# A change to a kernel

A Trainium2 kernel in raw Bass. Each change is traced through the code before it is run; then its result is given, and at the end why.

## The inputs

The reference program's inputs, by name, type and shape:

~~~text
x: float32 [16, 512, 128]
adj: float32 [512, 512]
L0_gnn_Wg0: float32 [128, 128]
L0_gnn_bg0: float32 [128]
L0_gnn_Wg1: float32 [128, 128]
L0_gnn_bg1: float32 [128]
L0_gnn_Wih: float32 [4, 512, 128]
L0_gnn_Whh: float32 [4, 512, 128]
L0_gnn_bih: float32 [4, 512]
L0_gnn_bhh: float32 [4, 512]
L1_gnn_alpha_train: float32 [512]
L1_gnn_w: float32 [128, 128]
L1_gnn_d: float32 [128]
L1_gnn_fc_in_w: float32 [128, 128]
L1_gnn_fc_in_b: float32 [128]
L2_gnn_W1: float32 [128, 128]
L2_gnn_b1: float32 [128]
L2_gnn_W2: float32 [128, 128]
L2_gnn_b2: float32 [128]
L3_gnn_W_lin: float32 [128, 128]
L3_gnn_W_val: float32 [128, 128]
L3_gnn_a: float32 [4, 32]
L3_gnn_W_out: float32 [128, 128]
L3_gnn_src: int32 [256]
L3_gnn_dst: int32 [256]
~~~

## The kernel

This version passes the check below. Parts that the changes do not touch are left out, as marked.

~~~python
from contextlib import ExitStack
from math import comb
import concourse.bass as bass
from concourse import mybir
F32 = mybir.dt.float32
I32 = mybir.dt.int32
ALU = mybir.AluOpType
ACT = mybir.ActivationFunctionType
AX = mybir.AxisListType
ds = bass.ds
P = 128
N = 512
C = N // P
B = 16
D = 128
TINY = 1e-30
HOUSE = N - 2
class Link:
    def __init__(self, eng, sem, lag=0):
        self.eng, self.sem, self.lag, self.n = eng, sem, lag, 0
    def __call__(self, ins):
        self.n += 1
        ins.then_inc(self.sem, 1)
        if self.n > self.lag:
            self.eng.wait_ge(self.sem, self.n - self.lag)
    def start(self, ins):
        self.n += 1
        ins.then_inc(self.sem, 1)
    def wait(self, back=0):
        self.eng.wait_ge(self.sem, self.n - back)
    def flush(self):
        self.eng.wait_ge(self.sem, self.n)
    def now(self, ins):
        self.n += 1
        ins.then_inc(self.sem, 1)
        self.flush()
    def restart(self):
        self.eng.sem_clear(self.sem)
        self.n = 0
def magnitude(dve, out, x):
    return dve.scalar_tensor_tensor(out=out, in0=x, scalar=-1.0, in1=x, op0=ALU.mult, op1=ALU.max)
def take(eng, sem, n=1):
    eng.wait_ge(sem, n)
    eng.sem_inc(sem, -n)
def allocators(nc, ctx):
    def sb(name, shape, dt=F32):
        return ctx.enter_context(nc.sbuf_tensor(name, shape, dt))
    def ps(name, shape, dt=F32):
        return ctx.enter_context(nc.psum_tensor(name, shape, dt))
    def sem(name):
        return ctx.enter_context(nc.semaphore(name))
    return sb, ps, sem
def laplacian(nc, k, adj, x, ins):
    with ExitStack() as ctx:
# ... lines 55 to 71 left out
        def _(sp):
# ... lines 73 to 75 left out
            def get(to, name, view):
                sp.dma_start(to, view(ins[name])).then_inc(k.weights_loaded, 16)
# ... lines 78 to 91 left out
            for i, name in enumerate(("L0_gnn_bg0", "L0_gnn_bg1", "L2_gnn_b2")):
                get(k.rows[:, i, :], name, lambda w: w.rearrange("(o r) -> o r", o=1))
            get(k.alpha[:], "L1_gnn_alpha_train", lambda w: w.rearrange("(o n) -> o n", o=1).broadcast_to([P, N]))
            for i, name in enumerate(("L3_gnn_src", "L3_gnn_dst")):
                get(k.edge_row[:, i, :], name, lambda w: w.rearrange("(o e) -> o e", o=1).broadcast_to([P, E]))
        @block.gpsimd
        def _(pool):
            link = Link(pool, pool_link)
            link(pool.memset(k.ones[:], 1.0))
            pool.affine_select(out=k.ident[:], in_=k.ones[:], compare_op=ALU.is_equal, fill=0.0, base=0,
                               pattern=[[-1, P]], channel_multiplier=1).then_inc(consts, 1)
            pool.iota(k.iota[:], pattern=[[1, N]], base=0, channel_multiplier=0,
                      allow_small_or_imprecise_dtypes=True).then_inc(consts, 1)
            pool.iota(k.node[:], pattern=[[P, C]], base=0, channel_multiplier=1,
                      allow_small_or_imprecise_dtypes=True).then_inc(consts, 1)
# ... lines 107 to 122 left out
        def _(act):
            act.wait_ge(deg_ready, 1)
            act.activation(sums[:, 5, :], sums[:, 4, :], ACT.Sqrt).then_inc(root_ready, 1)
        @block.vector
        def _(dve):
# ... lines 128 to 130 left out
            dve.wait_ge(consts, 3)
            link(dve.tensor_reduce(rows, k.adj[:], AX.X, ALU.add))
            for c in range(C):
                link(dve.tensor_tensor(dsel[:, c, :], k.adj[:, c, c * P:(c + 1) * P], k.ident[:], ALU.mult))
            link(dve.tensor_reduce(diag, dsel[:], AX.X, ALU.add))
            for c in range(C):
                dve.wait_ge(turn_ready, c + 1)
                dve.tensor_copy(k.adj_t[:, c, :], turned[:, c % 2, :]).then_inc(turn_used, 1)
            dve.wait_ge(turn_used, C)
            link(dve.tensor_reduce(cols, k.adj_t[:], AX.X, ALU.add))
            link(dve.tensor_tensor(deg, rows, cols, ALU.add))
            link(dve.tensor_tensor(deg, deg, diag, ALU.subtract))
# ... lines 143 to 146 left out
            dve.wait_ge(root_ready, 1)
            link(dve.reciprocal(inv, root))
            link(dve.tensor_tensor(inv, inv, deg, ALU.mult))
            link(dve.tensor_tensor(root, root, inv, ALU.add))
            link(dve.tensor_scalar(root, root, 0.5, None, ALU.mult))
            link(dve.reciprocal(inv, root))
            link(dve.tensor_tensor(inv, inv, good, ALU.mult))
            for c in range(C):
                dve.tensor_scalar(dsel[:, c, :], k.ident[:], inv[:, c:c + 1], None, ALU.mult).then_inc(diag_ready, 1)
            link(dve.tensor_tensor(k.neg[:], k.adj[:], k.adj_t[:], ALU.add))
            link(dve.tensor_scalar(tmp, good, -1.0, 1.0, ALU.mult, ALU.add))
            link(dve.tensor_scalar(inv, inv, 0.5, None, ALU.mult))
            dve.wait_ge(row_ready, 1)
            for c in range(C):
                link(dve.scalar_tensor_tensor(out=k.neg[:, c, :], in0=k.neg[:, c, :], scalar=inv[:, c:c + 1],
                                              in1=dinv_row[:], op0=ALU.mult, op1=ALU.mult))
            for c in range(C):
                here = k.neg[:, c, c * P:(c + 1) * P]
                link(dve.scalar_tensor_tensor(out=here, in0=k.ident[:], scalar=tmp[:, c:c + 1], in1=here,
                                              op0=ALU.mult, op1=ALU.add))
NB = 32
DELTA = 2.0 ** -50
HOSTS = range(3, 16)
WEIGHT_LOADS = 23
HALF = (slice(0, N // 2), slice(N // 2, N))
def tridiagonal(nc, k):
    with ExitStack() as ctx:
        sb, ps, sem = allocators(nc, ctx)
        BF16 = mybir.dt.bfloat16
        F16 = mybir.dt.float16
        PARTS = 3
        HALVES = 2
        A = sb("A", [P, C, N])
        parts = sb("A_parts", [P, HALVES, C, N], F16)
        row_size = sb("row_size", [P, C])
        scale = sb("scale", [P, 2], I32)
        largest = sb("largest", [P, 2])
        below = sb("below", [P, C, N])
        first = sb("first", [P, C, N])
        vwv = sb("vwv", [P, C, NB + 3, 4])
        x_parts = sb("x_parts", [P, C, PARTS], BF16)
        x_rest = sb("x_rest", [P, C])
        prod = sb("prod_x", [P, C, 2 * NB])
        xx = sb("xx", [P, 2, C])
        on_pairs = sb("x_on_pairs", [P, C, 2 * NB])
        on_pairs_sum = sb("x_on_pairs_sum", [P, 2 * NB + 4])
        ae_terms = sb("ae_terms", [P, C, 5])
        xx_sum = sb("xx_sum", [P, 2])
        prod_e = sb("prod_e", [P, C, 2 * NB + 1])
        corr_ae = sb("corr_ae", [P, 2, C])
        v_y_ae = sb("v_y_ae", [P, 2, C, PARTS + 1])
        y = sb("y", [P, C])
        vt_half = sb("vt_half", [P, C])
# ... lines 200 to 203 left out
        pp_sum = sb("pp_sum", [P, 2])
        sc = sb("sc", [P, 8])
        root = sb("root", [P, 1])
        tiny = sb("tiny", [P, 1])
# ... lines 208 to 224 left out
        graph_free = sem("graph_free")
        product = ps("product", [P, C, PARTS])
        totals = ps("totals", [P, 4])
        set_up = sem("set_up")
        dve_did = sem("tri_dve_did")
# ... lines 230 to 232 left out
        row_ready = sem("row_ready2")
        product_ready = sem("product_ready")
        dot_ready = sem("dot_ready")
        root_ready = sem("root_ready2")
        e_ready = sem("e_ready")
        column_ready = sem("column_ready")
        vt_ready = sem("vt_ready")
        half_ready = sem("half_ready")
        turned_ready = sem("turned_ready")
        sides_ready = sem("sides_ready")
        change_ready = sem("change_ready")
        cast_ready = sem("cast_ready")
        panel_kept = sem("panel_kept")
        pool_link = sem("tri_pool_link")
        scaled_ready = sem("x_scaled_ready")
        side_ready = sem("side_ready")
        x0_ready = sem("x0_ready")
        parts_ready = sem("x_parts_ready")
        newest_ready = sem("newest_ready")
        size_ready = sem("size_ready")
        largest_ready = sem("largest_ready")
        block = ctx.enter_context(nc.Block())
        q, q2, sgn, inv_nb, tau, k2, half_alpha = (sc[:, i:i + 1] for i in range(7))
        v1, v2 = totals[:, 0:1], totals[:, 1:2]
        panels = [(p, p * NB, min(NB, HOUSE - p * NB), p * NB // P) for p in range(N // NB)]
        pos = {}
        def window(c, start, steps):
            return vwv[:, c].rearrange("p j t -> p (j t)")[:, 8 + start:8 + start + 4 * steps]
        def norm_of(n):
            return totals[:, 2:4] if n >= 3 else change[:, 0, 0:2]
        @block.vector
        def _(dve):
            did = [0]
            def mark(ins, *name):
                did[0] += 1
                ins.then_inc(dve_did, 1)
                pos[name] = did[0]
            def after(*name):
                dve.wait_ge(dve_did, pos[name])
            def after_all():
                dve.wait_ge(dve_did, did[0])
            dve.wait_ge(set_up, 5)
            mark(dve.memset(vwv[:], 0.0), "clear")
            mark(dve.memset(v_y_ae[:], 0.0), "clear")
            mark(dve.tensor_reduce(row_size[:], k.neg[:], AX.X, ALU.add, apply_absolute_value=True), "row size")
            after("row size")
            dve.tensor_reduce(largest[:, 0:1], row_size[:], AX.X, ALU.max).then_inc(size_ready, 1)
            dve.wait_ge(largest_ready, 1)
            mark(dve.tensor_scalar(scale[:, 0:1], largest[:, 1:2].bitcast(I32), 0x7F800000, None, ALU.bitwise_and), "scale")
# ... lines 282 to 298 left out
            mark(dve.tensor_tensor(xx[:], vwv[:, :, 0, 1:3].rearrange("p c t -> p t c"),
                                   vwv[:, :, 0, 1].unsqueeze(1).broadcast_to([P, 2, C]), ALU.mult), "xx")
            mark(dve.tensor_tensor(x_rest[:], vwv[:, :, 0, 1], x_parts[:, :, 0], ALU.subtract), "x_rest")
            mark(dve.tensor_tensor(x_parts[:, :, 1], vwv[:, :, 0, 1], x_parts[:, :, 0], ALU.subtract), "x1")
            after("x1")
            mark(dve.tensor_tensor(x_parts[:, :, 2], x_rest[:], x_parts[:, :, 1], ALU.subtract), "x2", 0)
            mark(dve.tensor_reduce(xx_sum[:], xx[:], AX.X, ALU.add), "xx", 0)
            after_all()
            dve.sem_clear(dve_did)
            did[0] = 0
            dve.nop().then_inc(opened, 1)
            def split(p, c0):
                if c0 == C - 1:
                    return
                o = c0 * P
                n_casts = sum(C - pc0 for pp, _, _, pc0 in panels if pp < p and pc0 < C - 1)
                for i, r in enumerate(range(c0, C)):
                    dve.wait_ge(cast_ready, n_casts + i + 1)
                    mark(dve.tensor_tensor(parts[:, 1, r, o:N], A[:, r, o:N], parts[:, 0, r, o:N], ALU.subtract), "split", p)
            rows_made = [0]
            def step(j, row, c0, last):
                n = C - c0
                here, there = j % 2, 1 - j % 2
                new = min(j, 2)
                x, e = vwv[:, c0:C, here, 1], vwv[:, c0:C, here, 2]
                x_next, e_next = vwv[:, c0:C, there, 1], vwv[:, c0:C, there, 2]
                s, alpha = norm_of(n)[:, 0:1], norm_of(n)[:, 1:2]
                nb, h = off_panel[:, j:j + 1], tau_panel[:, j:j + 1]
                mask = below[:, c0:C, row + 1]
                corr, ae = corr_ae[:, 0, c0:C], corr_ae[:, 1, c0:C]
                w = vwv[:, c0:C, 2 + j, 1]
                def scaled(out, first_pair, count, by):
                    return dve.tensor_tensor(out.rearrange("p c (j t) -> p c j t", t=2),
                                             vwv[:, c0:C, 2 + first_pair:2 + first_pair + count, 0:2],
                                             by.rearrange("p (j t) -> p j t", t=2).unsqueeze(1).broadcast_to([P, n, count, 2]),
                                             ALU.mult)
                def pair_terms():
                    dve.wait_ge(coef_ready, row - row // NB)
                    mark(scaled(prod[:, c0:C, 0:2 * j], 0, j, coef[:, 0:2 * j]), "prod")
                dve.wait_ge(root_ready, row + 1)
                mark(dve.reciprocal(q, root[:]), "q")
                mark(dve.tensor_scalar(sgn, alpha, 0.0, 0.5, ALU.is_ge, ALU.subtract), "sgn")
                after("q")
                mark(dve.scalar_tensor_tensor(out=q2, in0=q, scalar=s, in1=root[:], op0=ALU.mult, op1=ALU.add), "q2")
                after("sgn")
                mark(dve.tensor_tensor(half_alpha, sgn, alpha, ALU.mult), "half_alpha")
                if j == 0:
                    dve.wait_ge(panel_kept, row // NB)
                    dve.wait_ge(column_ready, row + 1)
                    mark(dve.tensor_reduce(ae, prod_e[:, c0:C, 0:1], AX.X, ALU.add), "ae", row)
                elif n <= 2:
                    pair_terms()
                after("q2")
                mark(dve.tensor_tensor(nb, q2, sgn, ALU.mult), "nb")
                after("half_alpha")
                mark(dve.scalar_tensor_tensor(out=h, in0=q2, scalar=half_alpha, in1=s, op0=ALU.mult, op1=ALU.add), "h")
                if j and n > 2:
                    pair_terms()
                after("nb")
                mark(dve.scalar_tensor_tensor(out=v[:, c0:C], in0=e, scalar=nb, in1=x, op0=ALU.mult, op1=ALU.add), "v")
                if j:
                    mark(scaled(ae_terms[:, c0:C, 1:1 + 2 * new], j - new, new, coef[:, 2 * j:2 * j + 2 * new]), "ae_new")
                after("h")
                mark(dve.reciprocal(tau, h), "tau", row)
                dve.wait_ge(e_ready, row + 1)
                mark(dve.reciprocal(inv_nb, nb), "inv_nb", row)
                if j:
                    after("prod")
                    mark(dve.tensor_reduce(corr, prod[:, c0:C, 0:2 * j], AX.X, ALU.add), "corr")
                    after("ae_new")
                    mark(dve.tensor_reduce(ae, ae_terms[:, c0:C, 0:1 + 2 * new], AX.X, ALU.add), "ae", row)
                else:
                    mark(dve.memset(corr, 0.0), "corr")
                after("corr")
                if n > 1:
                    after("ae", row)
                    mark(dve.tensor_tensor(v_y_ae[:, :, c0:C, PARTS], corr_ae[:, :, c0:C],
                                           v[:, c0:C].unsqueeze(1).broadcast_to([P, 2, n]), ALU.mult), "v_corr_ae")
                    dve.wait_ge(product_ready, row + 1)
                    mark(dve.tensor_tensor(v_y_ae[:, 0, c0:C, 0:PARTS], product[:, c0:C, :],
                                           v[:, c0:C].unsqueeze(2).broadcast_to([P, n, PARTS]), ALU.mult), "v_y")
                    mark(dve.tensor_reduce(y[:, c0:C], product[:, c0:C, :], AX.X, ALU.add), "y_base")
                    after("v_y")
                    mark(dve.tensor_reduce(pp_sum[:], v_y_ae[:, :, c0:C, :].rearrange("p t c i -> p t (c i)"), AX.X, ALU.add),
                         "pp", row)
                else:
                    dve.wait_ge(product_ready, row + 1)
                    mark(dve.tensor_tensor(corr, product[:, c0, 0:1], corr, ALU.add), "pp", row)
                if n > 1:
                    after("y_base")
                    mark(dve.tensor_tensor(y[:, c0:C], y[:, c0:C], corr, ALU.add), "whole", row)
                    whole = y[:, c0:C]
                else:
                    whole = corr
                    pos["whole", row] = pos["pp", row]
                if not last and j >= 2:
                    rows_made[0] += 1
                    dve.wait_ge(row_ready, rows_made[0])
                    mark(scaled(prod_e[:, c0:C, 1:1 + 2 * (j - 1)], 0, j - 1, row_e[:, 0:2 * (j - 1)]), "prod_e", row + 1)
                after("whole", row)
                mark(dve.scalar_tensor_tensor(out=y_scaled[:, c0:C], in0=whole, scalar=inv_nb, in1=mask, op0=ALU.mult,
                                              op1=ALU.mult), "y_scaled")
                if not last:
                    dve.wait_ge(column_ready, row + 2)
                    if j >= 2:
                        after("prod_e", row + 1)
                    mark(dve.tensor_reduce(ae_terms[:, c0:C, 0], prod_e[:, c0:C, 0:1 + 2 * max(j - 1, 0)], AX.X, ALU.add),
                         "ae_old", row + 1)
                after("y_scaled")
# ... lines 408 to 414 left out
                dve.wait_ge(half_ready, row + 1)
                mark(dve.scalar_tensor_tensor(out=k2, in0=nb, scalar=v2, in1=v1, op0=ALU.mult, op1=ALU.add), "k2")
                if n >= 3:
                    after("x", row + 1)
                    mark(dve.tensor_tensor(xx[:, :, c0:C], vwv[:, c0:C, there, 1:3].rearrange("p c t -> p t c"),
                                           x_next.unsqueeze(1).broadcast_to([P, 2, n]), ALU.mult), "xx")
                    after("xx")
                    mark(dve.tensor_reduce(xx_sum[:], xx[:, :, c0:C], AX.X, ALU.add), "xx", row + 1)
                dve.wait_ge(side_ready, row + 1)
                after("k2")
                mark(dve.scalar_tensor_tensor(out=w, in0=vt_half[:, c0:C], scalar=k2, in1=side[:, c0:C], op0=ALU.mult,
                                              op1=ALU.subtract), "w", row)
                if not last:
                    after("w", row)
                    x_on_pairs = on_pairs[:, c0:C, 0:2 * j + 2] if n > 1 else on_pairs_sum[:, 0:2 * j + 2].unsqueeze(1)
                    mark(dve.tensor_tensor(x_on_pairs.rearrange("p c (j t) -> p c j t", t=2), vwv[:, c0:C, 2:3 + j, 1:3],
                                           x_next.unsqueeze(2).unsqueeze(3).broadcast_to([P, n, j + 1, 2]), ALU.mult),
                         "on_pairs", row + 1)
                if n > 1 and not last:
                    after("on_pairs", row + 1)
                    mark(dve.tensor_reduce(on_pairs_sum[:, 0:2 * j + 2], on_pairs[:, c0:C, 0:2 * j + 2].rearrange("p c f -> p f c"),
                                           AX.X, ALU.add), "on_pairs", row + 1)
            changed = 0
            for p, base, steps, c0 in panels:
# ... lines 439 to 474 left out
        def _(pool):
# ... lines 476 to 479 left out
            pool.affine_select(out=below[:], in_=below[:], compare_op=ALU.is_gt, fill=0.0, base=0,
                               pattern=[[P, C], [-1, N]], channel_multiplier=1).then_inc(set_up, 1)
            for t, value in ((k.refl, 0.0), (k.tau, 0.0), (k.off, 0.0), (tiny, TINY * 1e-6)):
                pool.memset(t[:], value).then_inc(set_up, 1)
            pool.wait_ge(size_ready, 1)
            pool.partition_all_reduce(largest[:, 1:2], largest[:, 0:1], P, bass.bass_isa.ReduceOp.max).then_inc(largest_ready, 1)
            for p, base, steps, c0 in panels:
# ... lines 487 to 489 left out
                for j in range(steps):
# ... lines 491 to 493 left out
                    nb, whole = off_panel[:, j:j + 1], (y[:, c0:C] if n > 1 else corr_ae[:, 0, c0:C])
                    pool.wait_ge(dve_did, pos["inv_nb", row])
                    link(pool.tensor_scalar(x_scaled[:, c0:C], x, tau, inv_nb, ALU.mult, ALU.mult))
                    pool.tensor_tensor(x_scaled[:, c0:C], x_scaled[:, c0:C], below[:, c0:C, row + 1], ALU.mult)\
                        .then_inc(scaled_ready, 1)
                    pool.wait_ge(dve_did, pos["ae", row])
                    link(pool.tensor_tensor(side[:, c0:C], corr_ae[:, 1, c0:C], nb.broadcast_to([P, n]), ALU.mult))
                    pool.wait_ge(dve_did, pos["whole", row])
# ... lines 502 to 509 left out
        def _(pe):
            def graph():
                made = [0]
                def bank():
                    if made[0]:
                        pe.wait_ge(graph_free, made[0])
                    made[0] += 1
                    return graph_ps
# ... lines 518 to 579 left out
            def norm(j, c0):
                n = C - c0
                if n >= 3:
                    pe.matmul(norm_of(n), k.ones[:], xx_sum[:], start=True, stop=True).then_inc(norm_ready, 1)
                    return
                for c in range(c0, C):
                    last = pe.matmul(norm_of(n), vwv[:, c, j % 2, 1:2].broadcast_to([P, P]), vwv[:, c, j % 2, 1:3],
                                     start=(c == c0), stop=(c == C - 1))
                last.then_inc(norm_ready, 1)
            def coefs(row, j):
                pe.wait_ge(newest_ready, row - row // NB)
                pe.wait_ge(dve_did, pos["on_pairs", row])
                used = 2 * j + 2 * min(j, 2)
                pe.matmul(coef[:, 0:used], k.ones[:], on_pairs_sum[:, 0:used], start=True, stop=True).then_inc(coef_ready, 1)
            def row_of(row, count):
                c = (row + 1) // P
                pe.matmul(row_e[:, 0:2 * count].rearrange("p (j t) -> p j t", t=2), first[:, c, row:row + 1].broadcast_to([P, P]),
                          vwv[:, c, 2:2 + count, 1:3], start=True, stop=True).then_inc(row_ready, 1)
            def products(c0, rows):
                for r in rows:
                    for c in range(c0, C):
                        for i in range(HALVES):
                            last = pe.matmul(product[:, r, 0:PARTS], parts[:, i, c, r * P:(r + 1) * P], x_parts[:, c, :],
                                             start=(c == c0 and i == 0), stop=(c == C - 1 and i == HALVES - 1))
                return last
            changed = 0
            pe.wait_ge(opened, 1)
            for p, base, steps, c0 in panels:
                n = C - c0
                for j in range(steps):
                    row = base + j
                    x_slot = j % 2
                    if row:
                        pe.wait_ge(e_ready, row)
                        pe.wait_ge(vt_ready, row)
                    if 2 <= j < steps - 1:
# ... lines 616 to 618 left out
                    if j:
                        pe.wait_ge(dve_did, pos["x" if n <= 2 else "xx", row])
                    norm(j, c0)
                    if j == 0:
                        pe.wait_ge(dve_did, pos["split", p] if n > 1 else pos["changed", p, C - 1])
                    if n > 1:
                        if row:
                            pe.wait_ge(parts_ready, row)
                        middle = c0 + (1 if n > 2 else 0)
                        if n > 2:
                            products(c0, range(c0, middle))
                        if j:
                            coefs(row, j)
                        products(c0, range(middle, C)).then_inc(product_ready, 1)
                    else:
                        if j:
                            coefs(row, j)
                        pe.matmul(product[:, c0, 0:1], A[:, c0, c0 * P:N], vwv[:, c0, x_slot, 1:2],
                                  start=True, stop=True).then_inc(product_ready, 1)
                    if p in HOSTS:
                        next(beside, None)
                    if n > 1:
                        pe.wait_ge(dve_did, pos["pp", row])
                        pe.matmul(totals[:, 0:2], k.ones[:], pp_sum[:], start=True, stop=True).then_inc(dot_ready, 1)
                    else:
                        pe.wait_ge(dve_did, pos["pp", row])
                        pe.matmul(totals[:, 0:2], v[:, c0:C].broadcast_to([P, P]), corr_ae[:, :, c0], start=True, stop=True)\
                            .then_inc(dot_ready, 1)
                o = c0 * P
                pe.wait_ge(vt_ready, base + steps)
                pe.wait_ge(dve_did, pos["w", base + steps - 1])
                for i in range(2):
                    for c in range(c0, C):
                        last = pe.transpose(change[0:4 * steps, i, c * P:(c + 1) * P], window(c, i, steps), k.ident[:])
                last.then_inc(turned_ready, 1)
                pe.wait_ge(sides_ready, 2 * (p + 1))
                for r in range(c0, C):
                    pe.matmul(change[:, r, o:N], vw_t[0:4 * steps, r * P:(r + 1) * P], wv_t[0:4 * steps, o:N],
# ... lines 657 to 665 left out
        def _(act):
            def graph():
                made = [0]
                def full():
                    made[0] += 1
                    act.wait_ge(graph_full, made[0])
                def steps(n):
                    for _ in range(n):
                        yield
                def weights():
                    turned = [to[:, 4 * i:4 * i + 4, :] for to in (wih_t, whh_t) for i in range(4)] + [k.sq_t[:]]
                    for to in turned:
                        yield from steps(2)
                        full()
                        act.copy(to, graph_ps[:].rearrange("p (g r) -> p g r", r=P)).then_inc(graph_free, 1)
                    yield from steps(1)
                    full()
                    act.copy(k.cols[:], graph_ps[:, 0:36]).then_inc(graph_free, 1)
                    yield from steps(2 * C)
                    full()
                    act.copy(rowsum[:], graph_ps[0:1, :]).then_inc(graph_free, 1)
# ... lines 687 to 703 left out
            def casts(p, c0, where):
                if c0 == C - 1:
                    return
                o = c0 * P
                for r in range(c0, C):
                    if p:
                        act.wait_ge(dve_did, pos["changed", p, r])
                    act.copy(parts[:, 0, r, o:N], A[:, r, o:N]).then_inc(cast_ready, 1)
            act.wait_ge(set_up, 5)
            act.wait_ge(opened, 1)
            for p, base, steps, c0 in panels:
                n = C - c0
                casts(p, c0, None)
                for j in range(steps):
                    row = base + j
                    if j == 0:
                        if n == 1:
                            act.wait_ge(dve_did, pos["changed", p, C - 1])
                        act.copy(prod_e[:, c0:C, 0], A[:, c0:C, row + 1]).then_inc(column_ready, 1)
                    act.wait_ge(norm_ready, row + 1)
                    act.activation(root[:], norm_of(n)[:, 0:1], ACT.Sqrt, bias=tiny[:]).then_inc(root_ready, 1)
                    act.copy(vwv[:, c0:C, 1 - j % 2, 2], first[:, c0:C, row + 1]).then_inc(e_ready, 1)
                    if p in HOSTS:
                        next(beside, None)
                    act.wait_ge(dve_did, pos["tau", row])
                    act.activation(vwv[:, c0:C, 2 + j, 0:3:2], v[:, c0:C].unsqueeze(2).broadcast_to([P, n, 2]), ACT.Copy,
                                   scale=tau).then_inc(vt_ready, 1)
                    act.wait_ge(vt_ready, row + 1)
                    act.activation(vt_half[:, c0:C], vwv[:, c0:C, 2 + j, 0], ACT.Copy, scale=0.5).then_inc(half_ready, 1)
                    if j + 1 < steps:
                        act.wait_ge(dve_did, pos["ae_old" if j else "ae", row])
                        act.copy(prod_e[:, c0:C, 0], A[:, c0:C, row + 2]).then_inc(column_ready, 1)
                    if n > 1:
                        act.wait_ge(dve_did, pos["x", row + 1])
                        act.copy(x_parts[:, c0:C, 0], vwv[:, c0:C, 1 - j % 2, 1]).then_inc(x0_ready, 1)
                    if j + 1 < steps:
                        c, new = (row + 2) // P, min(j + 1, 2)
                        act.wait_ge(dve_did, pos["w", row])
                        act.activation(on_pairs_sum[:, 2 * j + 2:2 * j + 2 + 2 * new].rearrange("p (j t) -> p j t", t=2),
                                       vwv[:, c, 3 + j - new:3 + j, 1:3], ACT.Copy, scale=first[:, c, row + 1:row + 2])\
                            .then_inc(newest_ready, 1)
                act.wait_ge(turned_ready, p + 1)
                act.copy(wv_t[0:4 * steps, c0 * P:N], change[0:4 * steps, 1, c0 * P:N]).then_inc(sides_ready, 1)
                act.activation(k.off[:, base:base + steps], off_panel[:, 0:steps], ACT.Copy, scale=-1.0)
                act.copy(k.tau[:, base:base + steps], tau_panel[:, 0:steps])
                act.copy(k.refl[:, c0:C, base:base + steps], vwv[:, c0:C, 2:2 + steps, 0])
                act.wait_ge(opened, p + 2)
# ... lines 751 to 753 left out
ROUNDS = 2
CUTS = 15
BLOCK = 8
SPLITS = (N // 32, N // 16, N // 8, N // 4, N // 2)
class Unit:
    def __init__(self, n, s, nb, nw, first, slot, t, gate0):
        self.n, self.s, self.nb, self.nw, self.first, self.slot, self.t, self.gate0 = n, s, nb, nw, first, slot, t, gate0
        self.size = nb * nw
        self.gates = [g for g in range(4) if t or g != 1]
        self.last = t == s - 1
def recurrent_units():
    units, gate = [], 0
    for s, nb in ((1, 1), (2, 2), (3, 2), (4, 4)):
        for i in range(B // nb // 2):
            for t in range(s):
                for slot in range(2):
                    u = Unit(len(units), s, nb, N // s, (2 * i + slot) * nb, slot, t, gate)
                    gate += len(u.gates)
                    units.append(u)
    return units
STEPS = 8
def eigen_and_graph(nc, k):
    L = C * CUTS
    H = N // 2
    BLOCKS = (1 + ROUNDS) * H // BLOCK
    BF16 = mybir.dt.bfloat16
    EXPONENT, TOP, ONE = 0x7F800000, 0x7F000000, 0x3F800000
    BITS = 6
    with ExitStack() as ctx:
# ... lines 783 to 823 left out
        S, S2, S3 = k.adj, k.u_t, sb("S3", [P, C, N])
# ... lines 825 to 828 left out
        M = sb("M", [P, STEPS + 1, D])
# ... lines 830 to 884 left out
        FUNCS = (ACT.Sigmoid, ACT.Sigmoid, ACT.Tanh, ACT.Sigmoid)
        COST_IH = {1: 0.65, 2: 0.85, 3: 0.85, 4: 1.05}
        shares = []
        ORDER = []
# ... lines 889 to 903 left out
        RATE = 5.0
        COST = {"power": 0.4, "term": 1.3, "back": 3.8, "turn": 1.2, "square": 4.8, "cube": 4.8, "sum": 4.8, "turn_x": 1.8,
                "once": 4.8, "twice": 4.8, "bias": 6.0}
        def cost_of(step):
            if step[0] == "gate":
                u = units[step[1]]
                return COST_IH[u.s] + (0.6 if u.t else 0.0)
            return COST[step[0]] if step[0] in COST else 3.4 if step[1] == 2 else 8.4
        by_batch = [(c, b) for b in range(B) for c in range(C)]
        def gate_bank(u, p):
            return ring[:, place["gate", u.n, p] % 4, 0:u.size]
# ... lines 915 to 929 left out
        def held(q, g, c):
            return acc[:, c, :, :] if g == 1 else k.x[:, c, q * 4:q * 4 + 4, :]
        def turned(b, j):
            return moved[:, j - 1, b % 4, :] if j else k.h[:, b, :]
        def windows(u):
            return k.h[:, u.first:u.first + u.nb, u.t:u.t + u.s * (u.nw - 1) + 1:u.s]
        def written(u):
            before = [v.n for v in units if v.s == u.s - 1 and v.last and v.first < u.first + u.nb and u.first < v.first + v.nb]
            return max(before) + 1
# ... lines 939 to 943 left out
            def gate_product(u, p):
                w, g = (u.s - 1) * 4, u.gates[p]
                here = gate_bank(u, p)
                if p == 0 and u.s > 1 and u.t == 0:
                    pe.wait_ge(state_ready, written(u))
                last = pe.matmul(here.rearrange("p (b w) -> p b w", w=u.nw), wih_t[:, w + g, :], windows(u),
                                 start=True, stop=(u.t == 0))
                if u.t:
                    if p == 0:
                        pe.wait_ge(state_ready, u.n - 1)
                    last = pe.matmul(here, whh_t[:, w + g, :], state[:, u.slot, 0:u.size], start=False, stop=True)
                return last
# ... lines 956 to 1017 left out
                        def ahead(c):
                            return pe.matmul(here, S3[:, c, nt * P:(nt + 1) * P],
                                             held(q, g + 1, c).rearrange("p b d -> p (b d)"), start=(c == 0),
                                             stop=(c == C - 1 and g == 1))
# ... lines 1022 to 1039 left out
            def rows_of(b, way, s):
                return sign[:, b, way, s:s + BLOCK, :].rearrange("p s l -> p (s l)")
# ... lines 1042 to 1082 left out
        def _(act):
            act.nop().then_inc(poly_free, 2)
            def squash(u):
                act.wait_ge(cell_ready, u.n + 1)
                act.activation(squashed[:, u.slot, 0:u.size], cell[:, u.slot, 0:u.size], ACT.Tanh).then_inc(tanh_ready, 1)
            act.activation(half, k.alpha[:], ACT.Sigmoid).then_inc(sigmoid_ready, 1)
            def graph():
                act.wait_ge(bias_added, 1)
# ... lines 1091 to 1186 left out
            def state_of(u):
                pool.wait_ge(tanh_ready, u.n + 1)
                og, th = gate[:, u.slot, 3, 0:u.size], squashed[:, u.slot, 0:u.size]
                if u.last:
                    pool.tensor_tensor(windows(u), og.rearrange("p (b w) -> p b w", w=u.nw),
                                       th.rearrange("p (b w) -> p b w", w=u.nw), ALU.mult).then_inc(state_ready, 1)
                else:
                    pool.tensor_tensor(state[:, u.slot, 0:u.size], og, th, ALU.mult).then_inc(state_ready, 1)
# ... lines 1195 to 1219 left out
        def _(dve):
# ... lines 1221 to 1250 left out
            def beside():
                j = blocks[0]
                blocks[0] += 1
                if j == at["moments"]:
                    norm.dve_moments(dve)
                if j == at["scale"]:
                    norm.dve_shift(dve)
# ... lines 1258 to 1325 left out
            def refine(first, pieces):
                link(dve.tensor_scalar(width[:], width[:], 1.0 / pieces, None, ALU.mult))
                link(dve.tensor_scalar(steps[:], k.iota[:, first:first + CUTS], width[:], None, ALU.mult))
                link(dve.tensor_tensor(cut, steps[:].unsqueeze(1).broadcast_to([P, C, CUTS]),
                                       k.lam[:].unsqueeze(2).broadcast_to([P, C, CUTS]), ALU.add))
                link.restart()
                sweep(scaled=(first == 0))
                link(dve.tensor_tensor(fewer, count[:].rearrange("p (g j) -> p g j", g=C),
                                       need[:].unsqueeze(2).broadcast_to([P, C, CUTS]), ALU.is_ge))
                link(dve.tensor_reduce(above[:], fewer, AX.X, ALU.add))
# ... lines 1336 to 1425 left out
            link(dve.tensor_tensor(gam[:], k.vec[:], k.vec[:], ALU.mult))
            dve.tensor_reduce(length[:], gam[:], AX.X, ALU.add).then_inc(length_ready, 1)
            dve.tensor_copy(tops[:, 0:1], k.lam[:, C - 1:C]).then_inc(top_ready, 1)
            dve.wait_ge(root_ready, 1)
# ... lines 1430 to 1434 left out
            def join(m, c):
                link(dve.tensor_scalar(se, k.off[:, m - 1:m], 0.0, 2.0, ALU.is_ge, ALU.mult))
                link(dve.tensor_scalar(se, se, -1.0, None, ALU.add))
                link(dve.tensor_tensor(ae, se, k.off[:, m - 1:m], ALU.mult))
                link(dve.tensor_tensor(a, k.vec[:, :, m - 1], length[:], ALU.mult))
                link(dve.tensor_tensor(b, k.vec[:, :, m], length[:], ALU.mult))
                link(dve.tensor_scalar(b, b, se, None, ALU.mult))
                link(dve.tensor_tensor(c, a, b, ALU.add))
                link(dve.tensor_tensor(d, a, b, ALU.subtract))
            def signs(out, x, factor=1.0):
                link(dve.tensor_scalar(out, x, 0.0, 2.0 * factor, ALU.is_ge, ALU.mult))
                link(dve.tensor_scalar(out, out, -factor, None, ALU.add))
# ... lines 1447 to 1480 left out
def back_transform(nc, k):
    LEVELS = 7
    with ExitStack() as ctx:
# ... lines 1484 to 1499 left out
        ALL = [(c, b) for c in range(C) for b in range(B)]
        @block.scalar
        def _(act):
            for first in range(0, C * B, 4):
                norm.sums(act, ALL[first:first + 4])
            norm.act_root(act)
            norm.act_tiles(act, ALL)
        @block.gpsimd
        def _(pool):
            pool.affine_select(out=upper[:], in_=k.ones[:], compare_op=ALU.is_gt, fill=0.0, base=0,
                               pattern=[[1, P]], channel_multiplier=-1).then_inc(consts, 1)
# ... lines 1511 to 1513 left out
            def mine(last):
                turn[0] += 1
                last.then_inc(pe_done, 1)
                pe.wait_ge(dve_done, turn[0])
# ... lines 1518 to 1558 left out
            def theirs():
                turn[0] += 1
                dve.wait_ge(pe_done, turn[0])
            def done():
                dve.drain().then_inc(dve_done, 1)
# ... lines 1564 to 1608 left out
class Moments:
# ... lines 1610 to 1639 left out
    def act_root(self, act):
        act.wait_ge(self.var_ready, 1)
        act.activation(self.root, self.squares, ACT.Sqrt).then_inc(self.root_ready, 1)
    def dve_scale(self, dve):
        self.dve_moments(dve)
        self.dve_shift(dve)
    def dve_moments(self, dve):
        dve.wait_ge(self.squared, C * B)
        dve.tensor_scalar(self.squares, self.squares, 1.0 / D, 1e-5, ALU.mult, ALU.add).then_inc(self.var_ready, 1)
    def dve_shift(self, dve):
        dve.wait_ge(self.root_ready, 1)
        dve.reciprocal(self.root, self.root).then_inc(self.link, 1)
        dve.wait_ge(self.link, 1)
        dve.tensor_tensor(self.shift, self.neg_mean, self.root, ALU.mult).then_inc(self.scale_ready, 1)
    def act_tiles(self, act, tiles):
        act.wait_ge(self.scale_ready, 1)
        for c, b in tiles:
            i = c * B + b
            to = self.k.x[:, c, b, :]
            act.activation(to, to, ACT.Identity, bias=self.shift[:, i:i + 1], scale=self.root[:, i:i + 1])\
                .then_inc(self.act_done, 1)
    def dve_tiles(self, dve, tiles):
        for c, b in tiles:
            i = c * B + b
            to = self.k.x[:, c, b, :]
            dve.tensor_scalar(to, to, self.neg_mean[:, i:i + 1], self.root[:, i:i + 1], ALU.add, ALU.mult)\
                .then_inc(self.dve_done, 1)
DVE_TILES = [(c, b) for c in range(C) for b in range(10)]
ACT_TILES = [(c, b) for c in range(C) for b in range(10, B)]
E = 256
HEADS = 4
EC = E // P
DH = D // HEADS
def spectral(nc, k):
    with ExitStack() as ctx:
# ... lines 1675 to 1742 left out
        def _(pool):
            pool.memset(a_cols[:], 0.0).then_inc(pool_done, 1)
        @block.vector
        def _(dve):
# ... lines 1747 to 1750 left out
            for i in range(B + 2):
# ... lines 1752 to 1757 left out
                if 0 <= b:
                    dve.wait_ge(ready[2], b + 1)
                    dve.tensor_tensor(res[:, :, b, :], bank[2][:, b % 2, :].rearrange("p (c d) -> p c d", d=D),
                                      bias[:].unsqueeze(1).broadcast_to([P, C, D]), ALU.add).then_inc(done[2], 1)
            for j in range(16):
                g, nt = j // C, j % C
# ... lines 1764 to 1845 left out
        def _(sp):
            for c in range(C):
                sp.wait_ge(norm.dve_done, (c + 1) * len(DVE_TILES) // C)
                sp.wait_ge(norm.act_done, (c + 1) * len(ACT_TILES) // C)
                sp.dma_start(out[:, c * P:(c + 1) * P, :].rearrange("b p d -> p b d"), k.x[:, c]).then_inc(stored, 16)
            sp.wait_ge(stored, 16 * C)
# ... lines 1852 to 1854 left out
            def theirs():
                turn[0] += 1
                pe.wait_ge(dve_done, turn[0])
            def mine(last):
                last.then_inc(pe_done, 1)
# ... lines 1860 to 1931 left out
        def _(act):
            act.wait_ge(to_act, 1)
            act.activation(log_row[:], tmp[:, 0, :], ACT.Ln).then_inc(act_done, 1)
            act.wait_ge(to_act, 2)
            act.activation(score[:], top[:], ACT.Exp).then_inc(act_done, 1)
            for b in range(B):
                act.wait_ge(added, b + 1)
                norm.sums(act, [(c, b) for c in range(C)])
            norm.act_root(act)
            norm.act_tiles(act, ACT_TILES)
# ... lines 1942 to 1945 left out
            def theirs():
                turn[0] += 1
                dve.wait_ge(pe_done, turn[0])
            def mine():
                dve.drain().then_inc(dve_done, 1)
# ... lines 1951 to 2038 left out
        k.alpha = sb("alpha", [P, N])
# ... lines 2040 to 2048 left out
            k.tau = sb("tau", [P, N])
# ... lines 2050 to 2068 left out
def kernel(**inputs):
# ... lines 2070 to 2075 left out
    for name in inputs:
        a = _np.ascontiguousarray(inputs[name])
        arrays[name + "_dram"] = a
        ins[name] = nc.dram_tensor(name + "_dram", a.shape, _mybir.dt.from_np(a.dtype), kind="ExternalInput").ap()
    out = nc.dram_tensor("out_dram", (16, 512, 128), _mybir.dt.float32, kind="ExternalOutput").ap()
# ... lines 2081 to 2084 left out
~~~

## The check

Each version is built for the chip and then run in the instruction-level simulator with its race detector on. The run must end, and the outputs must be finite and agree with the reference within bounds. A version can fail by a data race, a semaphore race, a deadlock, NaN or inf, wrong values, a read of memory that it has not written, or a refusal by the build. The simulator fills memory that was never written with NaN and refuses most reads of bytes that still belong to an earlier tile.

## Change 1, to the kernel above

~~~diff
--- before.py
+++ after.py
@@ -166,7 +166,7 @@
                                               op0=ALU.mult, op1=ALU.add))
 NB = 32
 DELTA = 2.0 ** -50
-HOSTS = range(3, 16)
+HOSTS_FROM, HOST_STEP = 1, 8
 WEIGHT_LOADS = 23
 HALF = (slice(0, N // 2), slice(N // 2, N))
 def tridiagonal(nc, k):
@@ -252,12 +252,14 @@
         size_ready = sem("size_ready")
         largest_ready = sem("largest_ready")
         block = ctx.enter_context(nc.Block())
-        q, q2, sgn, inv_nb, tau, k2, half_alpha = (sc[:, i:i + 1] for i in range(7))
+        q, q2, sgn, inv_nb, tau, k2 = (sc[:, i:i + 1] for i in range(6))
         v1, v2 = totals[:, 0:1], totals[:, 1:2]
         panels = [(p, p * NB, min(NB, HOUSE - p * NB), p * NB // P) for p in range(N // NB)]
         pos = {}
         def window(c, start, steps):
             return vwv[:, c].rearrange("p j t -> p (j t)")[:, 8 + start:8 + start + 4 * steps]
+        def hosts(p, j, n):
+            return p >= HOSTS_FROM and (n < C or j >= HOST_STEP)
         def norm_of(n):
             return totals[:, 2:4] if n >= 3 else change[:, 0, 0:2]
         @block.vector
@@ -340,8 +342,6 @@
                 mark(dve.tensor_scalar(sgn, alpha, 0.0, 0.5, ALU.is_ge, ALU.subtract), "sgn")
                 after("q")
                 mark(dve.scalar_tensor_tensor(out=q2, in0=q, scalar=s, in1=root[:], op0=ALU.mult, op1=ALU.add), "q2")
-                after("sgn")
-                mark(dve.tensor_tensor(half_alpha, sgn, alpha, ALU.mult), "half_alpha")
                 if j == 0:
                     dve.wait_ge(panel_kept, row // NB)
                     dve.wait_ge(column_ready, row + 1)
@@ -350,39 +350,39 @@
                     pair_terms()
                 after("q2")
                 mark(dve.tensor_tensor(nb, q2, sgn, ALU.mult), "nb")
-                after("half_alpha")
-                mark(dve.scalar_tensor_tensor(out=h, in0=q2, scalar=half_alpha, in1=s, op0=ALU.mult, op1=ALU.add), "h")
                 if j and n > 2:
                     pair_terms()
                 after("nb")
                 mark(dve.scalar_tensor_tensor(out=v[:, c0:C], in0=e, scalar=nb, in1=x, op0=ALU.mult, op1=ALU.add), "v")
                 if j:
                     mark(scaled(ae_terms[:, c0:C, 1:1 + 2 * new], j - new, new, coef[:, 2 * j:2 * j + 2 * new]), "ae_new")
+                mark(dve.scalar_tensor_tensor(out=h, in0=nb, scalar=alpha, in1=s, op0=ALU.mult, op1=ALU.add), "h")
+                if j:
+                    after("ae_new")
+                    mark(dve.tensor_reduce(ae, ae_terms[:, c0:C, 0:1 + 2 * new], AX.X, ALU.add), "ae", row)
+                    after("prod")
+                    mark(dve.tensor_reduce(corr, prod[:, c0:C, 0:2 * j], AX.X, ALU.add), "corr")
+                else:
+                    mark(dve.memset(corr, 0.0), "corr")
                 after("h")
                 mark(dve.reciprocal(tau, h), "tau", row)
-                dve.wait_ge(e_ready, row + 1)
-                mark(dve.reciprocal(inv_nb, nb), "inv_nb", row)
-                if j:
-                    after("prod")
-                    mark(dve.tensor_reduce(corr, prod[:, c0:C, 0:2 * j], AX.X, ALU.add), "corr")
-                    after("ae_new")
-                    mark(dve.tensor_reduce(ae, ae_terms[:, c0:C, 0:1 + 2 * new], AX.X, ALU.add), "ae", row)
-                else:
-                    mark(dve.memset(corr, 0.0), "corr")
-                after("corr")
+                dve.wait_ge(product_ready, row + 1)
                 if n > 1:
-                    after("ae", row)
+                    mark(dve.tensor_tensor(v_y_ae[:, 0, c0:C, 0:PARTS], product[:, c0:C, :],
+                                           v[:, c0:C].unsqueeze(2).broadcast_to([P, n, PARTS]), ALU.mult), "v_y")
+                    after("corr")
                     mark(dve.tensor_tensor(v_y_ae[:, :, c0:C, PARTS], corr_ae[:, :, c0:C],
                                            v[:, c0:C].unsqueeze(1).broadcast_to([P, 2, n]), ALU.mult), "v_corr_ae")
-                    dve.wait_ge(product_ready, row + 1)
-                    mark(dve.tensor_tensor(v_y_ae[:, 0, c0:C, 0:PARTS], product[:, c0:C, :],
-                                           v[:, c0:C].unsqueeze(2).broadcast_to([P, n, PARTS]), ALU.mult), "v_y")
+                    dve.wait_ge(e_ready, row + 1)
+                    mark(dve.reciprocal(inv_nb, nb), "inv_nb", row)
                     mark(dve.tensor_reduce(y[:, c0:C], product[:, c0:C, :], AX.X, ALU.add), "y_base")
-                    after("v_y")
+                    after("v_corr_ae")
                     mark(dve.tensor_reduce(pp_sum[:], v_y_ae[:, :, c0:C, :].rearrange("p t c i -> p t (c i)"), AX.X, ALU.add),
                          "pp", row)
                 else:
-                    dve.wait_ge(product_ready, row + 1)
+                    dve.wait_ge(e_ready, row + 1)
+                    mark(dve.reciprocal(inv_nb, nb), "inv_nb", row)
+                    after("corr")
                     mark(dve.tensor_tensor(corr, product[:, c0, 0:1], corr, ALU.add), "pp", row)
                 if n > 1:
                     after("y_base")
@@ -635,7 +635,7 @@
                             coefs(row, j)
                         pe.matmul(product[:, c0, 0:1], A[:, c0, c0 * P:N], vwv[:, c0, x_slot, 1:2],
                                   start=True, stop=True).then_inc(product_ready, 1)
-                    if p in HOSTS:
+                    if hosts(p, j, n):
                         next(beside, None)
                     if n > 1:
                         pe.wait_ge(dve_did, pos["pp", row])
@@ -723,7 +723,7 @@
                     act.wait_ge(norm_ready, row + 1)
                     act.activation(root[:], norm_of(n)[:, 0:1], ACT.Sqrt, bias=tiny[:]).then_inc(root_ready, 1)
                     act.copy(vwv[:, c0:C, 1 - j % 2, 2], first[:, c0:C, row + 1]).then_inc(e_ready, 1)
-                    if p in HOSTS:
+                    if hosts(p, j, n):
                         next(beside, None)
                     act.wait_ge(dve_did, pos["tau", row])
                     act.activation(vwv[:, c0:C, 2 + j, 0:3:2], v[:, c0:C].unsqueeze(2).broadcast_to([P, n, 2]), ACT.Copy,
~~~

### Trace

1. Hunks, in the diff's order.
   - `HOSTS` becomes `HOSTS_FROM, HOST_STEP = 1, 8`.
   - `half_alpha` (column 6 of `sc`) disappears, and `hosts(p, j, n)` is defined.
   - The `half_alpha` product and `after("sgn")` go.
   - `h` moves behind `v` and `ae_new`, as `nb * alpha + s`.
   - `ae` and `corr` move ahead of `tau` and swap order.
   - The `product_ready` wait moves up, `v_y` precedes `v_corr_ae`, and the `e_ready` wait and `inv_nb` move down. The wait before `pp` becomes `after("v_corr_ae")`.
   - The n == 1 branch gets its own `e_ready` wait, `inv_nb` and `after("corr")`.
   - PE and ACT call `next(beside, None)` under `hosts(p, j, n)`.

2. Host slots. c0 = p*32//128, so p = 0..3 has n = 4 and p = 4..15 has n = 3, 3, 3, 3, 2, ... 1. Before: panels 3..15, 12*32 + 30 = 414 slots. After: panels 1, 2, 3 give 24 each (j = 8..31), 72 in all, and panels 4..15 give 11*32 + 30 = 382. The total is 454, so no work is short of slots. `next(beside, None)` tolerates exhaustion.

3. Do PE and ACT still agree on slot numbers? Both evaluate the same function of p, j and n once a row, so slot s falls in the same row on both. The order inside `graph()` depends on slot number only. Can a slot deadlock with row work? ACT's slot comes after `root_ready` and `e_ready` of that row and before its wait on `tau`. PE's slot comes after `product_ready`. If ACT stands in `act.wait_ge(graph_full, made[0])` for PE's slot of the same row, PE must finish its products. By the printed lines those need `e_ready` and `vt_ready` at the previous row's count, the `x` or `xx` mark made in the previous row (at j == 0 the panel's `split` or `changed` mark), `parts_ready`, and `coefs`, which waits on `newest_ready` and `on_pairs` of earlier rows. None of them needs this row's `tau`. Panel 1, row 40: PE waits `e_ready >= 40`, and ACT has supplied 41 before its slot. No cycle arises.

4. Is the weight data there by row 40 of the first hosted panel? `graph` is partly left out, including PE's wait on `weights_loaded`. An earlier start can change only when such a wait is met; the printed copies go into `wih_t`, `whh_t`, `k.sq_t`, `k.cols` and `rowsum`, out of `graph_ps`, and none of these names occurs in the printed row work. The handshake `graph_full`/`graph_free` travels with the generator, so a bank is refilled only after `pe.wait_ge(graph_free, made[0])`.

5. `h`: `scalar_tensor_tensor(out=h, in0=nb, scalar=alpha, in1=s, ...)`. Is it legal? `alpha` and `s` are columns of one PSUM tensor (`totals` or `change`). The Trainium skill's page on PSUM allows VectorE one tensor input from PSUM and does not count pointer scalars. `s` is the one tensor; `alpha` is the [P, 1] pointer; `nb` lies in SBUF.
   The value: old was q2*(sgn*alpha) + s, new is (q2*sgn)*alpha + s. `sgn` is exactly +0.5 or -0.5, so the scaling is exact barring underflow and both forms round alike.

6. Ordering of `h`'s inputs. `nb` was marked, then `after("nb")` ran before `v`, so `nb` has landed. Does `nb` still see `sgn` with `after("sgn")` removed? Marks run `q`, `sgn`, `q2`. `after("q2")` demands the full count through `q2`, and every increment of `dve_did` shown comes from DVE, whose queue the skill calls strict FIFO. The count therefore includes `sgn`.

7. Does a PE write overtake the later PSUM read by `h`? The row's writes to `totals[:, 0:2]` wait on `pos["pp", row]`, marked well after `h`. The next norm into `totals[:, 2:4]`, or `change[:, 0, 0:2]` for n <= 2, waits on `x` or `xx` of the next row. The transposes into `change` wait on `w` of the last row. ACT's read of the norm is finished by `root_ready`. The bank of `h` is quiet.

8. `h` writes `tau_panel`, which ACT copies at a panel's end. At j == 0 `dve.wait_ge(panel_kept, row // NB)` still stands before `nb` and so before `h`.

9. Moved `ae` and `corr`, j > 0. `after("ae_new")` covers the terms and the older `ae_old` mark of column 0; `after("prod")` covers `prod`, marked in `pair_terms()` on both the n > 2 and n <= 2 paths. Overwriting last row's `corr_ae`: Pool's reads end in `side_ready`, waited for at `row + 1` before `w`. For n == 1 PE reads `corr_ae` for the dot, with `dot_ready` attached; the consumer `k2` reads `totals` in the previous row, its waits being partly left out and not altered.
   j == 0: `ae` was reduced in the earlier block and `corr` is a memset before `tau`.

10. `tau`: `after("h")` immediately precedes it. Row 0 count order is then q, sgn, q2, ae, nb, v, h, corr, tau. Last row's readers of `tau`, Pool's `x_scaled` and ACT's `vt`, fed `scaled` work and `half_ready`; DVE waited `half_ready` and `side_ready` at that row's end.

11. `v_y` now comes first. Who guarantees `v`? `v` is marked before `h`, and `after("h")` was passed for `tau`, so `v` has landed. `dve.wait_ge(product_ready, row + 1)` guards `product`. Can this earlier wait hang? Step 3 lists PE's needs in the printed lines: nothing marked after `tau` in this row is among them. The n == 1 product needs only the prior row's `x` and panel events, and also holds.

12. `v_corr_ae` follows `after("corr")`. It reads `ae` too, while `after("ae", row)` is gone. For j > 0 `ae` is marked directly before `corr`; for j == 0 much earlier. The `corr` count includes both. It writes column `PARTS` = 3, `v_y` columns 0..2, so they do not overlap.

13. `pp` waits `after("v_corr_ae")`; `v_y` has the smaller position, so both are present. `inv_nb` and `y_base` between them do not touch `v_y_ae`. `after("y_base")` before adding `corr` remains.

14. `inv_nb` and the moved `e_ready`. Pool waits `pos["inv_nb", row]`, then reads `tau` and `inv_nb`; `tau` precedes `inv_nb` in count on both branches. Pool's later wait on `pos["ae", row]` is now a smaller count and passes at once. What did `e_ready` protect? `e_next`, read by `xx` and `on_pairs` later; the wait still precedes `pp` and those reads. PE's knowledge through `pp` keeps it. Between the old and the new place only `corr`, `ae`, `v_y` and `v_corr_ae` run, and none reads `vwv` slot `there`. `v` reads `e` of slot `here`, covered by the previous row's wait.
    `y_scaled` reads `inv_nb`: `after("whole", row)` counts past it, in both branches.

15. n == 1: `pp` adds `product` to `corr` after `after("corr")`, `product_ready` and `inv_nb`. `pos["whole", row] = pos["pp", row]` follows, and PE's dot waits on the same mark.

16. Names: printed uses of `half_alpha` and `HOSTS` are all replaced. `hosts` is a closure in `tridiagonal`, visible to PE and ACT. `sc` keeps 8 columns.

17. Forecast. The riskiest new access is `v_y` reading `v` without the old `corr` wait; `after("h")` closes it, since `h` is marked behind `v`. The earlier host start rests on semaphores in partly unseen `graph` code, the chief residual doubt. No fault was found, so a pass is expected.

Verdict before the run: it passes the check (chance of passing: 88 in 100).

### Result

The version passed the check. It also gave the right result on a Trainium2 chip.

## Why change 1 passed

A near version failed with a data race:

~~~text
RaceCondition: Single-core race (core 0)
READ(sc) without proper synchronization with prior op WRITE(sc) which is DVE instruction #10551, but this READ is only synchronized with DVE instructions through #10550.
Prior Instruction I-21271 : DVE Reciprocal wait:S[e_ready]>=385 out=[dt.float32@sc_set+3:[[8, 128], [1, 1]]] in=[dt.float32@off_panel_set:[[32, 128], [1, 1]]]  update:S[tri_dve_did]++1
[cut]
~~~

From that version to this one:

~~~diff
--- before.py
+++ after.py
@@ -381,8 +381,8 @@
                          "pp", row)
                 else:
+                    dve.wait_ge(e_ready, row + 1)
+                    mark(dve.reciprocal(inv_nb, nb), "inv_nb", row)
                     after("corr")
                     mark(dve.tensor_tensor(corr, product[:, c0, 0:1], corr, ALU.add), "pp", row)
-                    dve.wait_ge(e_ready, row + 1)
-                    mark(dve.reciprocal(inv_nb, nb), "inv_nb", row)
                 if n > 1:
                     after("y_base")
~~~

The most fragile place is the one-chunk branch. There `pos["whole", row] = pos["pp", row]`, so `after("whole", row)` before `y_scaled` covers only marks up to `pp`, while `y_scaled` reads `scalar=inv_nb`. The passing version marks `inv_nb` before `pp`, so the wait for `pp` includes it. In the other branch `inv_nb` precedes `y_base` and "whole".

The near version marked `inv_nb` after `pp`. Its message names the Reciprocal writing `sc_set+3`, which is `inv_nb`, under `e_ready>=385`. That is row 384, the first with n = 1 and j = 0. The write is DVE #10551, the read is synchronized only through #10550, hence `pp`. The reader is cut off. Of the printed readers of `inv_nb`, Pool first waits for `pos["inv_nb", row]`, which leaves `y_scaled`, whose wait ends at `pp`.

The deciding rule is in the message: a DVE read needs a wait that covers the earlier DVE write, or an explicit drain between them. The Trainium skill's VectorE page agrees, measuring a stale [P, 1] scalar operand in the next op without a semaphore. No run of the near version on a chip is shown.

The other shortened waits hold by count: `after("q2")` includes `sgn`, `after("h")` includes `v`, and `after("corr")` includes `ae`.

The trace in hindsight. Step 14 decided it: `after("whole", row)` counts past `inv_nb` in both branches; step 15 gives the alias to `pp`.

Step 7 is false in "waits on `x` or `xx` of the next row": `if j:` skips that wait at j = 0. There the earlier wait on `pos["w", base + steps - 1]`, marked after `h`, covers the read.

Step 11 is false in "needs only the prior row's `x` and panel events": the PE queue also passes `e_ready` and `vt_ready`, and for j > 0 `coefs(row, j)` with `newest_ready` and `on_pairs`. None of these needs a later mark of the same row.

Step 14 is false in naming `on_pairs` as a reader of `e_next`: it reads `x_next` and the slots from 2 on of `vwv`. In the printed lines the row's DVE reader of `e_next` is `xx`, for n >= 3, and the next row's `v` reads it as `e`; both still come after the moved wait.

The slot counts 414 and 454 recount correctly. Steps 3, 4 and 9 rested partly on left-out lines; the pass settles the earlier host start in step 4 for the runs made.

To carry over. When a same-engine mark moves and a later wait names an alias such as `pos["whole", row] = pos["pp", row]`, check in every branch that each operand of the waiting instruction was marked at or before the aliased count.
